# A change to a kernel

A Trainium2 kernel in raw Bass. Each change is traced through the code before it is run; then its result is given, and at the end why.

## The inputs

From the reference program:

~~~python
kernel_name = 'mk_adj_resnorm_d2_adj_r2_a21315'
_drawn_inputs = setup_inputs
def setup_inputs(seed: int=0):
    np.random.seed(seed)
    _w = jnp.asarray
    def _rec_inputs():
        import jax
        import jax.numpy as jnp
        _gk = jax.random.key(seed)
        x = -0.000929 + 1 * jax.random.normal(jax.random.fold_in(_gk, 1), (4096, 128), jnp.float32)
        _a = jax.random.bernoulli(jax.random.fold_in(_gk, 2), 0.000976562, (4096, 4096))
        _af = _a.astype(jnp.float32)
        adj = _af
        return (x, adj)
    x, adj = _rec_inputs()
    def _L0_gnn_setup():
        import jax, jax.numpy as jnp
        import numpy as np
        N, D = (4096, 128)
        EDGE_PROB = 0.005
        COS_EPS = 1e-08
        key = jax.random.key(seed)
        kx, ka = jax.random.split(key)
        x = jax.random.normal(kx, (N, D), dtype=jnp.float32)
        adj = (jax.random.uniform(ka, (N, N)) < EDGE_PROB).astype(jnp.float32)
        return {'t': jnp.float32(0.0), 'x': x, 'adj': adj, 'alpha': jnp.float32(0.5), 'beta': jnp.float32(1.0)}
    _L0_gnn_all = _L0_gnn_setup()
    _L0_gnn_in = {k: v for k, v in _L0_gnn_all.items() if k in ('t', 'alpha', 'beta')}
    del _L0_gnn_all
    def _L1_gnn_setup():
        import jax, jax.numpy as jnp
        import numpy as np
        N = 8192
        IN_DIM = 128
        OUT_DIM = 128
        key = jax.random.key(seed)
        k1, k2, k3 = jax.random.split(key, 3)
        X = jax.random.normal(k1, (N, IN_DIM), dtype=jnp.float32)
        adjm = jax.random.uniform(k2, (N, N), dtype=jnp.float32)
        stdv = float(np.sqrt(2.0 / (IN_DIM + OUT_DIM)))
        weights = jax.random.uniform(k3, (IN_DIM, OUT_DIM), dtype=jnp.float32, minval=-stdv, maxval=stdv)
        return {'X': X, 'adjm': adjm, 'weights': weights}
    _L1_gnn_all = _L1_gnn_setup()
    _L1_gnn_in = {k: v for k, v in _L1_gnn_all.items() if k in ('weights',)}
    del _L1_gnn_all
    return {'x': x, 'adj': adj, 'L0_gnn_t': _L0_gnn_in['t'], 'L0_gnn_alpha': _L0_gnn_in['alpha'], 'L0_gnn_beta': _L0_gnn_in['beta'], 'L1_gnn_weights': _L1_gnn_in['weights']}
def setup_inputs(seed=0):
    import zlib
    import numpy as np
    out = dict(_drawn_inputs(seed))
    spreads = {}
    factors = {}
    for name, (base, spread) in spreads.items():
        noise = np.random.default_rng([zlib.crc32(name.encode()), seed]).standard_normal(out[name].shape)
        drawn = base * np.exp(spread * noise) if base else spread * noise
        out[name] = jnp.asarray(drawn.astype(out[name].dtype))
    for name, factor in factors.items():
        out[name] = (out[name] * factor).astype(out[name].dtype)
    return out
~~~

## The kernel

This version passes the check below. Parts that the changes do not touch are left out, as marked.

~~~python
from contextlib import ExitStack
import concourse.bass as bass
from concourse import mybir
ALU = mybir.AluOpType
ACT = mybir.ActivationFunctionType
AX = mybir.AxisListType
F32 = mybir.dt.float32
F16 = mybir.dt.float16
F8 = mybir.dt.float8e4
U8 = mybir.dt.uint8
U16 = mybir.dt.uint16
U32 = mybir.dt.uint32
I32 = mybir.dt.int32
P = 128
K = 2
BANK = 512
BYTE_TOP = (128, 8)
BYTE_F8_BITS = 0x40404040
BYTE_F8 = 2.0
XN_SCALE = 64.0
E_SCALE = 4096.0
X_SCALE = 4096.0
X1_SCALE = 256.0
LN_EPS = 1e-5
MIN_NORM = 1e-8
LOWEST = -3.0e38
def two_layer_gnn(nc, x, adj, alpha, beta, weights, out):
    N, D = x.shape
    R = N // P
    G = 4
    B = R // K
    Q = R // G
    CH = 1024
    C = N // CH
    TC = CH // P
    H = N // BANK
    TH = BANK // P
    LAG = 3
    TB = 4
    EXP_ORDER = (2, 3, 0, 1)
    ATTEND_ORDER = (0, 4, 1, 5, 2, 6, 3, 7)
    SLOT = (0, 2, 1, 3)
    FIRST_EXP = (0, 2, 3, 1)
    LAST_EXP = (0, 2, 3, 1)
    LATE_ATTEND = (0, 4, 5, 1, 2, 6, 7, 3)
    W = CH // 4
    assert D == P and C == 4 and H == 8 and R == 32 and Q == 8
    with ExitStack() as ctx:
        def sb(name, shape, dt):
            return ctx.enter_context(nc.sbuf_tensor(name, shape, dt))
        def psum(name, shape, dt):
            return ctx.enter_context(nc.psum_tensor(name, shape, dt))
        def sem(name):
            return ctx.enter_context(nc.semaphore(name))
        packT = sb("packT", [P, R // 2 * W], U32)
        stage = sb("stage", [P, G, C * W], U32)
        land = sb("land", [P, 2, C, CH], F32)
        x_keep = sb("x_keep", [P, R, D], F32)
        adj_bytes = sb("adj_bytes", [P, 2, N], U8)
        x_parts = sb("x_parts", [P, R, 2 * D], F16)
        xn_parts = sb("xn_parts", [P, 2, N], F16)
        xn_signed = sb("xn_signed", [P, 2, 2, P], F16)
        y_parts = sb("y_parts", [P, R, 2, D], F16)
        scores = sb("scores", [P, 2, N], F32)
        u = sb("u", [P, R, D], F32)
        eT_parts = sb("eT_parts", [P, TB, 2, BANK], F16)
        e_parts = sb("e_parts", [P, 2, 2, CH], F16)
        eTx = sb("eTx", [P, 2, 2, 2 * TC, P], F16)
        ident = sb("ident", [P, P], F32)
        col = sb("col", [P, 30], F32)
        packed = sb("packed", [P, 2, W], U32)
        norm2 = sb("norm2", [P, R, 2], F32)
        norm = sb("norm", [P, R], F32)
        norm_r = sb("norm_r", [P, R], F32)
        deg = sb("deg", [P, C, R], F32)
        deg_unit = sb("deg_unit", [P, C, 2], F32)
        dis = sb("dis", [P, R], F32)
        dis_out = sb("dis_out", [P, R], F32)
        cmax = sb("cmax", [P, 2, H], F32)
        csum = sb("csum", [P, 2, C], F32)
        stats = sb("stats", [P, G, 6], F32)
        mv = sb("mv", [P, G, 2], F32)
        std = sb("std", [P, G], F32)
        def c(n):
            return col[:, n:n + 1]
        alpha_c, beta_c, e_alpha, sigma, _, abs_beta = (c(n) for n in range(6))
        neg_max = [c(6), c(29)]
        total, r_total, gain = (c(n) for n in range(7, 10))
        attn_scale, x_up, dif_scale, _, _, eps_c = (c(n) for n in range(10, 16))
        great, pow2, rpow2 = c(16), c(18), c(20)
        sign_beta, top = c(24), c(25)
        table_loads = [c(26), c(27), c(28)]
        rstd = sb("rstd", [P, G], F32)
        ps_s = psum("ps_s", [P, 2, BANK], F32)
        ps_e = psum("ps_e", [P, 4, BANK], F32)
        ps_acc = psum("ps_acc", [P, BANK], F32)
        ps_at = psum("ps_at", [P, BANK], F32)
        x_loaded = [sem(f"x_loaded{q}") for q in range(C)]
        small_loaded = sem("small_loaded")
        eps_set = sem("eps_set")
        w_loaded = sem("w_loaded")
        land_full = [[sem(f"land_full{q}_{i}") for i in range(C)] for q in range(2)]
        ident_zero = sem("ident_zero")
        ident_done = sem("ident_done")
        squares_done = sem("squares_done")
        norms2_done = sem("norms2_done")
        root_done = sem("root_done")
        floor_set = sem("floor_set")
        dve_step = sem("dve_step")
        rnorm_done = sem("rnorm_done")
        xn_done = [sem(f"xn_done{q}") for q in range(C)]
        xnt_turned = sem("xnt_turned")
        xnt_hi = sem("xnt_hi")
        xnt_lo = sem("xnt_lo")
        sign_done = sem("sign_done")
        signed = sem("signed")
        top_done = sem("top_done")
        great_done = sem("great_done")
        great_turned = sem("great_turned")
        top_found = sem("top_found")
        great_spread = sem("great_spread")
        scales_done = sem("scales_done")
        alpha_exp = sem("alpha_exp")
        sigma_done = sem("sigma_done")
        x_scaled = sem("x_scaled")
        x_hi = sem("x_hi")
# ... lines 127 to 163 left out
        x1_hi = sem("x1_hi")
        x1_lo = sem("x1_lo")
        z_done = sem("z_done")
        z_kept = sem("z_kept")
        zw_done = sem("zw_done")
        out_done = sem("out_done")
        relu_done = sem("relu_done")
        out_stored = sem("out_stored")
        x_v = x.rearrange("(b p k) d -> p b (k d)", p=P, k=K)
        out_v = out.rearrange("(g b p k) d -> g p b (k d)", b=G // K, p=P, k=K)
        adj_v = adj.rearrange("(g b p k) j -> g b k p j", b=G // K, p=P, k=K)
        u_b = u[:, :, :].rearrange("p (b k) d -> p b (k d)", k=K)
        x_b = x_keep[:, :, :].rearrange("p (b k) d -> p b (k d)", k=K)
        late = scores[:, 0, :]
        wts = late[:, 2 * BANK:2 * BANK + P]
        zT = late[:, 0:2 * BANK].rearrange("p (a i) -> p a i", a=2)
        early = scores[:, 1, :]
        zw_ps = [ps_acc, ps_at]
        attn_ps = [ps_acc[:, :], ps_e[:, 3, :]]
        sum_ps = [ps_s[:, 0, :], ps_s[:, 1, :], ps_e[:, 2, :], ps_e[:, 3, :]]
        ones = eT_parts[0:1, 1, 1, 0:2 * P].bitcast(F32)
        mean = [mv[:, n, 0:1] for n in range(G)]
        var = [mv[:, n, 1:2] for n in range(G)]
        words = [adj_bytes[:, q, :].bitcast(U32).rearrange("p (i w) -> p i w", i=C) for q in range(2)]
        packed_half = [packed[:, m, :].bitcast(U16) for m in range(2)]
        stages = [land[:, 0, :, :].bitcast(U32), stage[:, :, :]]
        quads8 = [a.bitcast(F8).rearrange("p n (b i k) -> p b k n i", b=B, k=K) for a in stages]
        stage8 = [stage[:, n, :].bitcast(F8).rearrange("p (b i k) -> p b i k", b=B, k=K) for n in range(G)]
        def score_bank(h, start):
            return ps_e[:, h - 2 if h < 4 else h - 4, :] if start and h % 4 >= 2 else ps_s[:, h % 2, :]
        block = ctx.enter_context(nc.Block())
        @block.sync
        def _(sp):
            for q in range(C):
                sp.dma_start(x_b[:, 4 * q:4 * q + 4, :], x_v[:, 4 * q:4 * q + 4, :]).then_inc(x_loaded[q], 16)
            def land_piece(b, k, i):
                sp.dma_start(land[:, k % 2, i, :],
                             adj_v[b, k // K, k % K, :, i * CH:(i + 1) * CH]).then_inc(land_full[k % 2][i], 16)
            def turn_adj(m, q):
                sp.wait_ge(packed_done, 2 * m + 2)
                sp.dma_start_transpose(packT[:, bass.ds(m * W, W)].bitcast(U16).rearrange("p (a i) -> p a i", i=P),
                                       packed_half[q]).wait_op(x_loaded[0], 16, "sem-ge").then_inc(adj_turned, 16)
            def turn_ex(r, q, n):
                sp.wait_ge(ex_lo, 2 * r + (n + 1))
                sp.dma_start_transpose(eTx[:, q, n, :, :],
                                       e_parts[:, n, :, :].rearrange("p a j -> p (a j)")).wait_op(
                                           x_loaded[0], 16, "sem-ge").then_inc(ex_turned[n], 16)
            sp.dma_start(beta_c, beta.rearrange("(a o) -> a o", o=1).to_broadcast([P, 1])).then_inc(small_loaded, 16)
            sp.dma_start(alpha_c, alpha.rearrange("(a o) -> a o", o=1).to_broadcast([P, 1])).then_inc(small_loaded, 16)
            for k in range(G):
                for i in range(C):
                    if k >= 2:
                        sp.wait_ge(cast_done, (k - 2) * C + i + 1)
                    land_piece(0, k, i)
                    if k == G - 1 and i == 2:
                        turn_ex(0, 0, 0)
            turn_ex(0, 0, 1)
            turn_ex(1, 1, 0)
            turn_adj(0, 0)
            def turn(b, k):
                r, q = b * G + (k - (G - 1)), 1 - k % 2
                turn_ex(r, q, 1)
                for i in range(C):
                    sp.wait_ge(cast_done, b * (G * C) + ((k - 2) * C + i + 1))
                    land_piece(b, k, i)
                if q == 0:
                    turn_adj(b * 2 + (k // 2 - 1), 1 - k // 2)
                turn_ex(r + 1, 1 - q, 0)
            for k in range(G):
                turn(1, k)
            with sp.Fori(2, Q) as b:
                for k in range(G):
                    turn(b, k)
            for r in range(R - G + 1, R):
                turn_ex(r, r % 2, 1)
                if r < R - 1:
                    turn_ex(r + 1, (r + 1) % 2, 0)
            turn_adj(R // 2 - 1, 1)
            sp.wait_ge(e_turned, R * TB)
            sp.wait_ge(ex_lo, 2 * R)
            sp.dma_start(wts, weights).then_inc(w_loaded, 16)
            with sp.Fori(0, Q - 1) as g:
                sp.wait_ge(out_done, g * G + G)
                sp.dma_start(out_v[g], u_b[:, bass.ds(g * 2, 2), :]).then_inc(out_stored, 16)
            for b in range(2):
                sp.wait_ge(out_done, R - 2 + 2 * b)
                sp.dma_start(out_v[Q - 1, :, b, :], u_b[:, B - 2 + b, :]).then_inc(out_stored, 16)
            sp.wait_ge(out_stored, 16 * (Q + 1))
        @block.gpsimd
        def _(pool):
            nc.gpsimd.memset(ones, 1.0)
            nc.gpsimd.memset(ident[:, :], 0.0).then_inc(ident_zero, 1)
            pool.wait_ge(ident_zero, 1)
            nc.gpsimd.affine_select(out=ident[:, :], in_=ident[:, :], compare_op=ALU.not_equal, fill=1.0, base=0,
                                    pattern=[[-1, P]], channel_multiplier=1).then_inc(ident_done, 1)
            def unit_rows(q):
                pool.wait_ge(rnorm_done, q + 1)
                nc.gpsimd.tensor_tensor(
                    early[:, q * CH:(q + 1) * CH].rearrange("p (r d) -> p r d", d=D), x_keep[:, q * TC:(q + 1) * TC, :],
                    norm_r[:, q * TC:(q + 1) * TC].unsqueeze(2).to_broadcast([P, TC, D]),
                    ALU.mult).then_inc(xn_done[q], 1)
            def sign_block(r, q, j, first=False):
                if not first:
                    pool.wait_ge(s_done, r * H - H)
                nc.gpsimd.tensor_tensor(xn_signed[:, q, :, :], xn_parts[:, :, bass.ds(r * P + (SLOT[j] - j) * P, P)],
                                        sign_beta.unsqueeze(2).to_broadcast([P, 2, P]), ALU.mult).then_inc(signed, 1)
            def pack(r, q, m, s, first=False):
                pool.wait_ge(cast_done, r * C + C)
                if q == 0:
                    if not first:
                        pool.wait_ge(adj_turned, m * 16 - 16)
                    nc.gpsimd.tensor_tensor(packed[:, s, :], words[q][:, 0, :], words[q][:, 1, :],
                                            ALU.add).then_inc(pack_step, 1)
                    pool.wait_ge(pack_step, m * 5 + 1)
                    nc.gpsimd.tensor_tensor(packed[:, s, :], packed[:, s, :], words[q][:, 2, :],
                                            ALU.add).then_inc(pack_step, 1)
                    pool.wait_ge(pack_step, m * 5 + 2)
                else:
                    pool.wait_ge(packed_done, r)
                    for i in range(C - 1):
                        nc.gpsimd.tensor_tensor(packed[:, s, :], packed[:, s, :], words[q][:, i, :],
                                                ALU.add).then_inc(pack_step, 1)
                        pool.wait_ge(pack_step, m * 5 + (3 + i))
                nc.gpsimd.tensor_tensor(packed[:, s, :], packed[:, s, :], words[q][:, 3, :],
                                        ALU.add).then_inc(packed_done, 1)
            def ex_high(r, q, n, first=False, place=0):
                pool.wait_ge(exp_done, r * C + (n + 1 + place))
                if not first:
                    pool.wait_ge(ex_turned[n], r * 16)
                nc.gpsimd.tensor_scalar(e_parts[:, n, 0, :], scores[:, q, (n + 2) * CH:(n + 3) * CH], E_SCALE, 1.0,
                                        ALU.mult, ALU.mult).wait_op(sign_done, 1, "sem-ge").then_inc(ex_hi, 1)
            def x_high(q):
                nc.gpsimd.tensor_scalar(x_parts[:, q * TC:(q + 1) * TC, 0:D], x_keep[:, q * TC:(q + 1) * TC, :], x_up, 1.0,
                                        ALU.mult, ALU.mult).then_inc(x_hi, 1)
            def x_split(q, n):
                nc.gpsimd.tensor_scalar(u[:, q * TC:(q + 1) * TC, :], x_keep[:, q * TC:(q + 1) * TC, :], x_up, 1.0,
                                        ALU.mult, ALU.mult).then_inc(x_scaled, 1)
                x_high(q)
                pool.wait_ge(x_scaled, n + 1)
                pool.wait_ge(x_hi, q + 1)
                nc.gpsimd.tensor_tensor(x_parts[:, q * TC:(q + 1) * TC, D:2 * D], u[:, q * TC:(q + 1) * TC, :],
                                        x_parts[:, q * TC:(q + 1) * TC, 0:D], ALU.subtract).then_inc(x_lo, 1)
            def minus_x(q):
                pool.wait_ge(x_lo, 3)
                nc.gpsimd.tensor_scalar(u[:, q * TC:(q + 1) * TC, :], x_keep[:, q * TC:(q + 1) * TC, :], sigma, -1.0,
                                        ALU.mult, ALU.mult).then_inc(u_init, 1)
# ... lines 310 to 328 left out
            for i in range(C):
                for q in range(2):
                    nc.gpsimd.memset(deg_unit[:, i, q:q + 1], 1.0 / (BYTE_TOP[q] >> i)).then_inc(deg_step, 1)
            pool.wait_ge(sigma_done, 1)
            minus_x(0)
# ... lines 334 to 339 left out
            def two_rows(r, m, s):
                sign_block(r + 2, 0, 2 - 2 * s)
                pack(r + 1, 1, m, s)
                ex_high(r + 1, 1, 0)
                ex_high(r + 1, 1, 1)
                sign_block(r + 3, 1, 3 - 2 * s)
                pack(r + 2, 0, m + 1, 1 - s)
                ex_high(r + 2, 0, 0)
                ex_high(r + 2, 0, 1)
# ... lines 349 to 360 left out
            deg_q = deg[:, :, :].rearrange("p c (m q) -> p c m q", q=2)
            nc.gpsimd.tensor_tensor(deg_q, deg_q, deg_unit[:, :, :].unsqueeze(2).to_broadcast([P, C, R // 2, 2]),
                                    ALU.mult).then_inc(deg_step, 1)
            pool.wait_ge(deg_step, 2 * C + 1)
            nc.gpsimd.tensor_tensor(deg[:, 0:2, :], deg[:, 0:2, :], deg[:, 2:4, :], ALU.add).then_inc(deg_step, 1)
            pool.wait_ge(deg_step, 2 * C + 2)
            nc.gpsimd.tensor_tensor(dis[:, :], deg[:, 0, :], deg[:, 1, :], ALU.add).then_inc(deg_step, 1)
            pool.wait_ge(deg_step, 2 * C + 3)
            nc.gpsimd.tensor_scalar(dis[:, :], dis[:, :], 1.0, 1.0, ALU.mult, ALU.max).then_inc(deg_done, 1)
            ex_high(R - 2, 0, 0)
            ex_high(R - 2, 0, 1)
            pack(R - 1, 1, R // 2 - 1, 1)
            pool.wait_ge(dis_done, 1)
            def y_rows(q):
                y_q = x_keep[:, q * TC:(q + 1) * TC, :]
                nc.gpsimd.tensor_tensor(y_q, y_q, norm_r[:, q * TC:(q + 1) * TC].unsqueeze(2).to_broadcast([P, TC, D]),
                                        ALU.mult).then_inc(y_done, 1)
            y_rows(0)
            y_rows(1)
            y_rows(2)
            ex_high(R - 1, 1, 0, place=1)
            ex_high(R - 1, 1, 1, place=1)
            y_rows(3)
        @block.scalar
        def _(act):
            def squares(q):
                act.wait_ge(x_loaded[q], 16)
                nc.scalar.activation(early[:, q * CH:(q + 1) * CH],
                                     x_keep[:, q * TC:(q + 1) * TC, :].rearrange("p r d -> p (r d)"),
                                     ACT.Square).then_inc(squares_done, 1)
            def block_squares(q, a):
                if a == 0:
                    act.wait_ge(floor_set, 1)
                    act.wait_ge(x_loaded[q], 16)
                for r in range(q * TC + a * TC // 2, q * TC + (a + 1) * TC // 2):
                    ins = nc.scalar.activation(early[:, r * P:(r + 1) * P], x_keep[:, r, :], ACT.Square,
                                               accum_out=norm2[:, r, 0:1])
                if a == 1:
                    ins.then_inc(squares_done, 1)
            def norm_root(q):
                act.wait_ge(norms2_done, q + 1)
                nc.scalar.activation(norm[:, q * TC:(q + 1) * TC], norm[:, q * TC:(q + 1) * TC], ACT.Sqrt,
                                     scale=1.0 / (XN_SCALE * XN_SCALE)).then_inc(root_done, 1)
            def cast(r, q, i, first=False):
                if not first:
                    act.wait_ge(packed_done, r - 1)
                act.wait_ge(land_full[q][i], r * 8 + (16 - 8 * q))
                nc.scalar.activation(adj_bytes[:, q, i * CH:(i + 1) * CH], land[:, q, i, :], ACT.Copy,
                                     scale=float(BYTE_TOP[q] >> i), accum_out=deg[:, i, bass.ds(r, 1)]).then_inc(cast_done, 1)
            act.wait_ge(eps_set, 1)
            nc.scalar.activation(table_loads[0], eps_c, ACT.Sqrt)
            def turned_high(g):
                act.wait_ge(xnt_turned, g + 1)
                nc.scalar.activation(xn_parts[:, 0, g * BANK:(g + 1) * BANK], ps_e[:, g % 4, :],
                                     ACT.Copy).then_inc(xnt_hi, 1)
            squares(0)
            squares(1)
            norm_root(0)
            squares(2)
            norm_root(1)
            block_squares(3, 0)
            turned_high(0)
            norm_root(2)
            block_squares(3, 1)
            turned_high(1)
            norm_root(3)
            turned_high(2)
            turned_high(3)
            cast(0, 0, 0, first=True)
            turned_high(4)
            turned_high(5)
            turned_high(6)
            turned_high(7)
            cast(0, 0, 1, first=True)
            nc.scalar.activation(table_loads[0], eps_c, ACT.Exp)
            cast(0, 0, 2, first=True)
            cast(0, 0, 3, first=True)
            cast(1, 1, 0, first=True)
            cast(1, 1, 1, first=True)
            def exps(r, q, i, order=EXP_ORDER):
                if i == order[0]:
                    act.wait_ge(max_done, r + 1)
                piece = scores[:, q, i * CH:(i + 1) * CH]
                nc.scalar.activation(piece, piece, ACT.Exp, bias=neg_max[q], scale=abs_beta,
                                     accum_out=csum[:, q, i:i + 1]).then_inc(exp_done, 1)
            def e_high(r, b, first=False, order=ATTEND_ORDER):
                act.wait_ge(e_turned, r * TB + (b + 1))
                if not first:
                    act.wait_ge(attn_part, r * H + (order.index(b) + 1 - H))
                nc.scalar.activation(eT_parts[:, b, 0, :], ps_e[:, b % 2, :], ACT.Copy,
                                     scale=E_SCALE).then_inc(e_hi, 1)
            def row(r, q, order=ATTEND_ORDER):
                for h in range(H):
                    if h % 2 == 0:
                        e_high(r, h // 2, order=order)
                    if h < C:
                        cast(r + 2, q, h)
                    else:
                        exps(r + 1, 1 - q, EXP_ORDER[h - C])
# ... lines 460 to 468 left out
            e_high(0, 3, first=True)
            act.wait_ge(small_loaded, 32)
            nc.scalar.activation(e_alpha, alpha_c, ACT.Exp, scale=-1.0).then_inc(alpha_exp, 1)
            cast(2, 0, 0)
# ... lines 473 to 483 left out
            def y_high(q):
                act.wait_ge(y_done, q + 1)
                nc.scalar.activation(y_parts[:, q * TC:(q + 1) * TC, 0, :], x_keep[:, q * TC:(q + 1) * TC, :],
                                     ACT.Copy).then_inc(y_hi, 1)
            e_high(R - 2, 0)
            e_high(R - 2, 1)
            act.wait_ge(deg_done, 1)
            nc.scalar.activation(dis[:, :], dis[:, :], ACT.Sqrt).then_inc(deg_root, 1)
            nc.scalar.activation(table_loads[1], eps_c, ACT.Exp)
# ... lines 493 to 507 left out
            def root(r, n):
                act.wait_ge(var_done, r + 1)
                nc.scalar.activation(std[:, n:n + 1], var[n], ACT.Sqrt, bias=eps_c).then_inc(std_done, 1)
            def x1_high(r):
                act.wait_ge(x1_done, r + 1)
                nc.scalar.activation(x_parts[:, r, 0:D], u[:, r, :], ACT.Copy, scale=X1_SCALE).then_inc(x1_hi, 1)
            def step(r, n, first=False):
                root(r, n % 2)
                if not first:
                    x1_high(r - 1)
# ... lines 518 to 523 left out
            def keep_z(j, rows):
                act.wait_ge(z_done, j + 1)
                if j >= 2:
                    act.wait_ge(zw_done, j - 1)
                nc.scalar.activation(zT[:, j % 2, 0:rows * P], ps_s[:, j % 2, 0:rows * P], ACT.Copy,
                                     scale=1.0 / (BYTE_F8 * X1_SCALE)).then_inc(z_kept, 1)
            def roots(j, rows):
                act.wait_ge(var_done, R + j + 1)
                nc.scalar.activation(std[:, 0:rows], mv[:, 0:rows, 1], ACT.Sqrt, bias=eps_c).then_inc(std_done, 1)
            keep_z(0, G)
            for j in range(1, Q - 1):
                keep_z(j, G)
                roots(j - 1, G)
            keep_z(Q - 1, 2)
            roots(Q - 2, G)
            keep_z(Q, 2)
            roots(Q - 1, 2)
            roots(Q, 2)
        @block.vector
        def _(dve):
            steps = [0]
            def link(ins):
                steps[0] += 1
                ins.then_inc(dve_step, 1)
                dve.wait_ge(dve_step, steps[0])
            nc.vector.memset(eps_c, LN_EPS).then_inc(eps_set, 1)
            nc.vector.memset(top, 0.0)
            nc.vector.memset(norm2[:, :, 1:2], MIN_NORM * MIN_NORM).then_inc(floor_set, 1)
            def norms2(q):
                dve.wait_ge(squares_done, q + 1)
                if q < C - 1:
                    link(nc.vector.tensor_reduce(norm2[:, q * TC:(q + 1) * TC, 0],
                                                 early[:, q * CH:(q + 1) * CH].rearrange("p (r d) -> p r d", d=D),
                                                 AX.X, ALU.add))
                nc.vector.tensor_reduce(norm[:, q * TC:(q + 1) * TC], norm2[:, q * TC:(q + 1) * TC, :], AX.X,
                                        ALU.max).then_inc(norms2_done, 1)
            def rnorm(q):
                dve.wait_ge(root_done, q + 1)
                nc.vector.reciprocal(norm_r[:, q * TC:(q + 1) * TC], norm[:, q * TC:(q + 1) * TC]).then_inc(rnorm_done, 1)
            def xnt_low(g):
                dve.wait_ge(xnt_hi, g + 1)
                nc.vector.tensor_tensor(xn_parts[:, 1, g * BANK:(g + 1) * BANK], ps_e[:, g % 4, :],
                                        xn_parts[:, 0, g * BANK:(g + 1) * BANK], ALU.subtract).then_inc(xnt_lo, 1)
            norms2(0)
            rnorm(0)
            norms2(1)
            rnorm(1)
            norms2(2)
            rnorm(2)
            xnt_low(0)
            norms2(3)
            rnorm(3)
            xnt_low(1)
            nc.vector.tensor_reduce(great, norm[:, :], AX.X, ALU.max).then_inc(great_done, 1)
            dve.wait_ge(small_loaded, 32)
            link(nc.vector.tensor_scalar(sign_beta, beta_c, 0.0, 2.0, ALU.is_ge, ALU.mult))
            link(nc.vector.tensor_scalar(sign_beta, sign_beta, -1.0, None, ALU.add))
            nc.vector.tensor_scalar(abs_beta, beta_c, sign_beta, None, ALU.mult).then_inc(sign_done, 1)
            xnt_low(2)
            xnt_low(3)
            dve.wait_ge(great_turned, 1)
            nc.vector.tensor_reduce(top[0:1, :], ps_at[0:1, 0:P], AX.X, ALU.max).then_inc(top_found, 1)
            xnt_low(4)
            dve.wait_ge(great_spread, 1)
            link(nc.vector.tensor_scalar(pow2, ps_at[:, 2 * P:2 * P + 1], 1e-30, 1e30, ALU.max, ALU.min))
            link(nc.vector.tensor_scalar(pow2.bitcast(I32), pow2.bitcast(I32), 0x7F800000, None, ALU.bitwise_and))
            link(nc.vector.reciprocal(rpow2, pow2))
            nc.vector.tensor_scalar(x_up, rpow2, X_SCALE / XN_SCALE, None, ALU.mult).then_inc(scales_done, 1)
            xnt_low(5)
            def mask(r, q, h, start=False):
# ... lines 594 to 606 left out
            def row_max(r, q):
                dve.wait_ge(scores_done, r * H + H)
                nc.vector.tensor_reduce(top, cmax[:, q, :], AX.X, ALU.max, negate=True).then_inc(top_done, 1)
                dve.wait_ge(top_done, r + 1)
                nc.vector.tensor_scalar(neg_max[q], top, abs_beta, None, ALU.mult).then_inc(max_done, 1)
            def e_low(r, b):
                dve.wait_ge(e_hi, r * TB + (b + 1))
                nc.vector.scalar_tensor_tensor(eT_parts[:, b, 1, :], ps_e[:, b % 2, :], E_SCALE,
                                               eT_parts[:, b, 0, :], ALU.mult, ALU.subtract).then_inc(e_lo, 1)
            def ex_low(r, q, n):
                dve.wait_ge(ex_hi, 2 * r + (n + 1))
                nc.vector.scalar_tensor_tensor(e_parts[:, n, 1, :], scores[:, q, (n + 2) * CH:(n + 3) * CH], E_SCALE,
                                               e_parts[:, n, 0, :], ALU.mult, ALU.subtract).then_inc(ex_lo, 1)
            def attn_add(r, q):
                dve.wait_ge(attn_part, r * H + H)
                dve.wait_ge(total_done, 3 * r + 3)
                nc.vector.scalar_tensor_tensor(u[:, r, :], attn_ps[q][:, 0:D], gain, u[:, r, :],
                                               ALU.mult, ALU.add).then_inc(u_half, 1)
                dve.wait_ge(u_half, r + 1)
                nc.vector.scalar_tensor_tensor(u[:, r, :], attn_ps[q][:, D:2 * D], gain, u[:, r, :],
                                               ALU.mult, ALU.add).then_inc(attn_read, 1)
            def total_step(r, q, n, start=False):
                if n == 0:
# ... lines 630 to 634 left out
                else:
# ... lines 636 to 638 left out
                    ins = nc.vector.tensor_scalar(gain, r_total, attn_scale, None, ALU.mult)
                ins.then_inc(total_done, 1)
            def x_low(q):
                dve.wait_ge(x_hi, q + 1)
                nc.vector.scalar_tensor_tensor(x_parts[:, q * TC:(q + 1) * TC, D:2 * D], x_keep[:, q * TC:(q + 1) * TC, :],
                                               x_up, x_parts[:, q * TC:(q + 1) * TC, 0:D],
                                               ALU.mult, ALU.subtract).then_inc(x_lo_dve, 1)
# ... lines 646 to 682 left out
            def stage_block(r, n, pieces=range(C), to=1):
                for i in pieces:
                    up = 6 - ((3 if n % 2 else 7) - i)
                    nc.vector.tensor_scalar(stages[to][:, bass.ds(n, 1), i * W:(i + 1) * W],
                                            packT[:, bass.ds(r * P + (-P if n % 2 else 0), W)].unsqueeze(1), abs(up),
                                            BYTE_F8_BITS, ALU.logical_shift_left if up >= 0 else ALU.logical_shift_right,
                                            ALU.bitwise_and).then_inc(staged, 1)
            def degrees():
                dve.wait_ge(deg_root, 1)
                link(nc.vector.reciprocal(dis[:, :], dis[:, :]))
                nc.vector.tensor_scalar(norm_r[:, :], dis[:, :], x_up, None, ALU.mult).then_inc(dis_done, 1)
                nc.vector.tensor_scalar(dis_out[:, :], dis[:, :], dif_scale, None, ALU.mult).then_inc(dis_done, 1)
            def y_low(q):
                dve.wait_ge(y_hi, q + 1)
                nc.vector.tensor_tensor(y_parts[:, q * TC:(q + 1) * TC, 1, :], x_keep[:, q * TC:(q + 1) * TC, :],
                                        y_parts[:, q * TC:(q + 1) * TC, 0, :], ALU.subtract).then_inc(y_lo, 1)
            def row(r, q, second=False, spread=None):
                for h in range(H):
                    if h < C:
# ... lines 702 to 762 left out
            def head0(r, n, first=False):
                ps = sum_ps[n] if first else ps_e[:, n, :]
                nc.vector.scalar_tensor_tensor(u[:, r, :], ps[:, 0:D], dis_out[:, bass.ds(r, 1)], u[:, r, :],
                                               ALU.mult, ALU.add).then_inc(hi_added, 1)
                dve.wait_ge(hi_added, r + 1)
                nc.vector.scalar_tensor_tensor(u[:, r, :], ps[:, D:2 * D], dis_out[:, bass.ds(r, 1)], u[:, r, :],
                                               ALU.mult, ALU.add).then_inc(sums_read, 1)
                dve.wait_ge(sums_read, r + 1)
                nc.vector.bn_stats(stats[:, n % 2, :], u[:, r, :]).wait_op(sign_done, 1, "sem-ge").then_inc(bn_done, 1)
                dve.wait_ge(bn_done, r + 1)
                nc.vector.bn_aggr(mv[:, n % 2, :], stats[:, n % 2, :]).wait_op(sign_done, 1, "sem-ge").then_inc(var_done, 1)
            def x1_norm(r, q):
                dve.wait_ge(std_done, r + 1)
                nc.vector.reciprocal(rstd[:, q:q + 1], std[:, q:q + 1]).then_inc(rstd_done, 1)
                dve.wait_ge(rstd_done, r + 1)
                nc.vector.tensor_scalar(u[:, r, :], u[:, r, :], mean[q], rstd[:, q:q + 1], ALU.subtract,
                                        ALU.mult).then_inc(x1_done, 1)
            def x1_low(r):
                dve.wait_ge(x1_hi, r + 1)
                nc.vector.scalar_tensor_tensor(x_parts[:, r, D:2 * D], u[:, r, :], X1_SCALE, x_parts[:, r, 0:D],
                                               ALU.mult, ALU.subtract).then_inc(x1_lo, 1)
            def step(r, n, ahead, lag=2, first=False, to=1):
                if to == 0:
                    stage_block(ahead, n, to=0)
                dve.wait_ge(rows_done, r + 1)
                if to == 1:
                    stage_block(ahead, n)
                head0(r, n, first)
                if lag >= 1:
                    x1_norm(r - 1, (n + 1) % 2)
                if lag >= 2:
                    x1_low(r - 2)
# ... lines 795 to 804 left out
            def relu_add(j, r, rows):
                dve.wait_ge(zw_done, j + 1)
                nc.vector.scalar_tensor_tensor(u[:, r:r + rows, :], zw_ps[j % 2][:, 0:rows * P].rearrange(
                    "p (n d) -> p n d", d=D), 0.0, u[:, r:r + rows, :], ALU.max, ALU.add).then_inc(relu_done, 1)
                dve.wait_ge(relu_done, j + 1)
                for n in range(rows):
                    nc.vector.bn_stats(stats[:, n, :], u[:, r + n, :]).then_inc(bn_done, 1)
                for n in range(rows):
                    dve.wait_ge(bn_done, R + r + n + 1)
                    ins = nc.vector.bn_aggr(mv[:, n, :], stats[:, n, :])
                ins.then_inc(var_done, 1)
            def x2_norm(j, r, rows):
                dve.wait_ge(std_done, R + j + 1)
                nc.vector.reciprocal(rstd[:, 0:rows], std[:, 0:rows]).then_inc(rstd_done, 1)
                dve.wait_ge(rstd_done, R + j + 1)
                for n in range(rows):
                    nc.vector.tensor_scalar(u[:, r + n, :], u[:, r + n, :], mean[n], rstd[:, n:n + 1], ALU.subtract,
                                            ALU.mult).then_inc(out_done, 1)
            for n in range(G):
                stage_block(G + n, n)
            for j in range(1, Q):
                relu_add(j - 1, (j - 1) * G, G)
                if j < Q - 1:
                    dve.wait_ge(z_done, j)
                    for n in range(G):
                        stage_block((j + 1) * G + n, n, to=(j + 1) % 2)
                x2_norm(j - 1, (j - 1) * G, G)
            relu_add(Q - 1, R - G, 2)
            x2_norm(Q - 1, R - G, 2)
            relu_add(Q, R - 2, 2)
            x2_norm(Q, R - 2, 2)
        @block.tensor
        def _(pe):
            pe.wait_ge(ident_done, 1)
            def keep_busy(n):
                for _ in range(n):
                    nc.tensor.matmul(ps_acc[:, 0:P], ident[:, :], ident[:, :], start=True, stop=True)
            keep_busy(24)
            def turn_rows(g):
                pe.wait_ge(xn_done[g // 2], 1)
                if g >= 4:
                    pe.wait_ge(xnt_lo, g - 3)
                for n in range(TH):
                    t = TH * g + SLOT[n]
                    ins = nc.tensor.transpose(ps_e[:, g % 4, n * P:(n + 1) * P], early[:, t * P:(t + 1) * P],
                                              ident[:, :])
                ins.then_inc(xnt_turned, 1)
            def cosines(r, q, h, start=False):
                if start:
                    pe.wait_ge(xnt_lo, max(h + 1, 6) if h >= 2 else h + 1)
                if h == 0:
                    pe.wait_ge(signed, r + 1)
                if start and h in (4, 5):
                    pe.wait_ge(scores_done, h - 3)
                elif not start:
                    pe.wait_ge(scores_done, r * H + (h - 1))
                o = h * BANK
                for part, other in ((0, 0), (0, 1), (1, 0)):
                    ins = nc.tensor.matmul(score_bank(h, start), xn_signed[:, q, part, :], xn_parts[:, other, o:o + BANK],
                                           start=(part == 0 and other == 0), stop=(part == 1))
                ins.then_inc(s_done, 1)
            def turn_e(r, q, b, start=False, order=EXP_ORDER):
                if b % 2 == 0:
                    pe.wait_ge(exp_done, r * C + (order.index(b // 2) + 1))
                if not (start and b < 2):
                    pe.wait_ge(e_lo, r * TB + (b - 1))
                for n in range(TH):
                    t = TH * b + n
                    ins = nc.tensor.transpose(ps_e[:, b % 2, n * P:(n + 1) * P], scores[:, q, t * P:(t + 1) * P],
                                              ident[:, :])
                ins.then_inc(e_turned, 1)
            def attend(r, q, k, start=False, early=False, order=ATTEND_ORDER):
                b = order[k]
                if b < TB:
                    pe.wait_ge(e_lo, r * TB + (b + 1))
                else:
                    pe.wait_ge(ex_turned[b // 2 - 2], r * 16 + 16)
                if k == 0 and not early:
                    pe.wait_ge(attn_read, r - 1)
                if start:
                    if b % 2 == 0:
                        pe.wait_ge(*((x_lo, 1), (x_lo_dve, 1), (x_lo, 2), (x_lo, 3))[b // 2])
                for n in range(TH):
                    t, slot = TH * b + SLOT[n], TH * (b % 2) + n
                    if b < TB:
                        hi, lo = (eT_parts[:, b, a, n * P:(n + 1) * P] for a in range(2))
                    else:
                        hi, lo = (eTx[:, q, b // 2 - 2, a * TC + slot, :] for a in range(2))
                    nc.tensor.matmul(attn_ps[q][:, 0:2 * D], hi, x_parts[:, t, :],
                                     start=(k == 0 and n == 0), stop=(k == H - 1 and n == TH - 1),
                                     skip_group_check=True)
                    ins = nc.tensor.matmul(attn_ps[q][:, 0:D], lo, x_parts[:, t, 0:D],
                                           start=False, stop=(k == H - 1 and n == TH - 1), skip_group_check=True)
                ins.then_inc(attn_part, 1)
            y_tiles = [y_parts[:, t, :, :] for t in range(R)]
            def sums(r, i):
                if i == 0:
                    pe.wait_ge(staged, r * C + C)
                if r == 0:
                    pe.wait_ge(y_lo, i + 1)
                for t in range(i * TC, (i + 1) * TC):
                    ins = nc.tensor.matmul(sum_ps[r][:, 0:2 * D], stage8[r][:, t // K, :, t % K], y_tiles[t],
                                           start=(t == 0), stop=(t == R - 1))
                if i == C - 1:
                    ins.then_inc(rows_done, 1)
            def row(r, q, second=False):
                for h in range(H):
                    if h % 2 == 0:
                        turn_e(r, q, h // 2)
                    if h < C:
                        cosines(r + 1, 1 - q, h + C)
                    else:
                        cosines(r + 2, q, h - C)
                    if h >= LAG:
                        attend(r, q, h - LAG, early=second)
                    else:
                        attend(r - 1, 1 - q, h + H - LAG, second, order=range(H) if second else ATTEND_ORDER)
            turn_rows(0)
            turn_rows(1)
            keep_busy(3)
            turn_rows(2)
            turn_rows(3)
            keep_busy(5)
            turn_rows(4)
            turn_rows(5)
            pe.wait_ge(great_done, 1)
            nc.tensor.transpose(ps_at[0:1, 0:P], great, ident[:, :]).then_inc(great_turned, 1)
            keep_busy(3)
            pe.wait_ge(top_found, 1)
            nc.tensor.matmul(ps_at[:, 2 * P:2 * P + 1], ones, top[0:1, :],
                             start=True, stop=True).then_inc(great_spread, 1)
            turn_rows(6)
            turn_rows(7)
            for h in range(H):
                cosines(0, 0, h, start=True)
            def first_attend(k):
                attend(0, 0, k, start=True, early=True, order=range(H))
            cosines(1, 1, 0)
            cosines(1, 1, 1)
            keep_busy(3)
            turn_e(0, 0, 0, True, FIRST_EXP)
            turn_e(0, 0, 1, True, FIRST_EXP)
# ... lines 947 to 976 left out
            def late_attend(k):
                attend(R - 2, 0, k, order=LATE_ATTEND)
# ... lines 979 to 988 left out
            def last_attend(k):
                attend(R - 1, 1, k, order=range(H))
            def first_sums(i):
                for r in range(G - 1):
                    sums(r, i)
# ... lines 994 to 1007 left out
            def whole_row(r, n):
                pe.wait_ge(staged, r * C + C)
                pe.wait_ge(sums_read, r + (1 - G))
                for t in range(R):
                    b, k = t // K, t % K
                    ins = nc.tensor.matmul(ps_e[:, n, 0:2 * D], stage8[n][:, b, :, k], y_tiles[t],
                                           start=(t == 0), stop=(t == R - 1))
                    if t == 0:
                        ins.wait_op(ident_done, 1, "sem-ge")
                ins.then_inc(rows_done, 1)
            def z_w(j, q, rows, reuse=True):
                pe.wait_ge(z_kept, j + 1)
                if reuse:
                    pe.wait_ge(relu_done, j - 1)
                for n in range(rows):
                    ins = nc.tensor.matmul(zw_ps[q][:, n * P:(n + 1) * P], zT[:, q, n * P:(n + 1) * P], wts,
                                           start=True, stop=True)
                ins.then_inc(zw_done, 1)
            def z_rows(j, q, quad, n, rows, reuse=True, turn=None, first=False):
                pe.wait_ge(staged, quad * (G * C) + (R * C + G * C))
                if reuse:
                    pe.wait_ge(z_kept, j - 1)
                for t in range(R):
# ... lines 1031 to 1035 left out
                    for part in range(2):
# ... lines 1037 to 1039 left out
                        if t == 0 and part == 0:
                            ins.wait_op(ident_done, 1, "sem-ge")
                    if t == R // 4 and turn:
                        turn()
                ins.then_inc(z_done, 1)
            pe.wait_ge(attn_read, R)
            for i in range(C):
# ... lines 1047 to 1060 left out
_INS = ["x", "adj", "L0_gnn_alpha", "L0_gnn_beta", "L1_gnn_weights"]
def kernel(**inputs):
# ... lines 1063 to 1068 left out
    for name in _INS:
        a = _np.ascontiguousarray(inputs[name])
        arrays[f"in_{name}"] = a
        args.append(nc.dram_tensor(f"in_{name}", a.shape, _mybir.dt.from_np(a.dtype), kind="ExternalInput").ap())
    res = nc.dram_tensor("out_0", (4096, 128), _mybir.dt.float32, kind="ExternalOutput").ap()
# ... lines 1074 to 1077 left out
~~~

## The check

Each version is built for the chip and then run in the instruction-level simulator with its race detector on. The run must end, and the outputs must be finite and agree with the reference within bounds. A version can fail by a data race, a semaphore race, a deadlock, NaN or inf, wrong values, a read of memory that it has not written, or a refusal by the build. The simulator fills memory that was never written with NaN and refuses most reads of bytes that still belong to an earlier tile.

## Change 1, to the kernel above

~~~diff
--- before.py
+++ after.py
@@ -69,7 +69,6 @@
         ident = sb("ident", [P, P], F32)
         col = sb("col", [P, 30], F32)
         packed = sb("packed", [P, 2, W], U32)
-        norm2 = sb("norm2", [P, R, 2], F32)
         norm = sb("norm", [P, R], F32)
         norm_r = sb("norm_r", [P, R], F32)
         deg = sb("deg", [P, C, R], F32)
@@ -89,6 +88,7 @@
         attn_scale, x_up, dif_scale, _, _, eps_c = (c(n) for n in range(10, 16))
         great, pow2, rpow2 = c(16), c(18), c(20)
         sign_beta, top = c(24), c(25)
+        one = c(13)
         table_loads = [c(26), c(27), c(28)]
         rstd = sb("rstd", [P, G], F32)
         ps_s = psum("ps_s", [P, 2, BANK], F32)
@@ -102,10 +102,12 @@
         land_full = [[sem(f"land_full{q}_{i}") for i in range(C)] for q in range(2)]
         ident_zero = sem("ident_zero")
         ident_done = sem("ident_done")
+        one_set = sem("one_set")
+        raw_turned = sem("raw_turned")
+        norms_summed = sem("norms_summed")
         squares_done = sem("squares_done")
         norms2_done = sem("norms2_done")
         root_done = sem("root_done")
-        floor_set = sem("floor_set")
         dve_step = sem("dve_step")
         rnorm_done = sem("rnorm_done")
         xn_done = [sem(f"xn_done{q}") for q in range(C)]
@@ -179,6 +181,7 @@
         zT = late[:, 0:2 * BANK].rearrange("p (a i) -> p a i", a=2)
         early = scores[:, 1, :]
         zw_ps = [ps_acc, ps_at]
+        norm_ps = ps_at[:, 3 * P:3 * P + R]
         attn_ps = [ps_acc[:, :], ps_e[:, 3, :]]
         sum_ps = [ps_s[:, 0, :], ps_s[:, 1, :], ps_e[:, 2, :], ps_e[:, 3, :]]
         ones = eT_parts[0:1, 1, 1, 0:2 * P].bitcast(F32)
@@ -252,6 +255,7 @@
         @block.gpsimd
         def _(pool):
             nc.gpsimd.memset(ones, 1.0)
+            nc.gpsimd.memset(one, 1.0).then_inc(one_set, 1)
             nc.gpsimd.memset(ident[:, :], 0.0).then_inc(ident_zero, 1)
             pool.wait_ge(ident_zero, 1)
             nc.gpsimd.affine_select(out=ident[:, :], in_=ident[:, :], compare_op=ALU.not_equal, fill=1.0, base=0,
@@ -383,20 +387,10 @@
             y_rows(3)
         @block.scalar
         def _(act):
-            def squares(q):
-                act.wait_ge(x_loaded[q], 16)
-                nc.scalar.activation(early[:, q * CH:(q + 1) * CH],
-                                     x_keep[:, q * TC:(q + 1) * TC, :].rearrange("p r d -> p (r d)"),
+            def raw_squares(g):
+                act.wait_ge(raw_turned, g + 1)
+                nc.scalar.activation(u[:, TH * g:TH * g + TH, :].rearrange("p n d -> p (n d)"), ps_s[:, g % 2, :],
                                      ACT.Square).then_inc(squares_done, 1)
-            def block_squares(q, a):
-                if a == 0:
-                    act.wait_ge(floor_set, 1)
-                    act.wait_ge(x_loaded[q], 16)
-                for r in range(q * TC + a * TC // 2, q * TC + (a + 1) * TC // 2):
-                    ins = nc.scalar.activation(early[:, r * P:(r + 1) * P], x_keep[:, r, :], ACT.Square,
-                                               accum_out=norm2[:, r, 0:1])
-                if a == 1:
-                    ins.then_inc(squares_done, 1)
             def norm_root(q):
                 act.wait_ge(norms2_done, q + 1)
                 nc.scalar.activation(norm[:, q * TC:(q + 1) * TC], norm[:, q * TC:(q + 1) * TC], ACT.Sqrt,
@@ -413,15 +407,18 @@
                 act.wait_ge(xnt_turned, g + 1)
                 nc.scalar.activation(xn_parts[:, 0, g * BANK:(g + 1) * BANK], ps_e[:, g % 4, :],
                                      ACT.Copy).then_inc(xnt_hi, 1)
-            squares(0)
-            squares(1)
+            raw_squares(0)
+            raw_squares(1)
+            raw_squares(2)
             norm_root(0)
-            squares(2)
+            raw_squares(3)
             norm_root(1)
-            block_squares(3, 0)
+            raw_squares(4)
+            raw_squares(5)
             turned_high(0)
             norm_root(2)
-            block_squares(3, 1)
+            raw_squares(6)
+            raw_squares(7)
             turned_high(1)
             norm_root(3)
             turned_high(2)
@@ -548,15 +545,10 @@
                 dve.wait_ge(dve_step, steps[0])
             nc.vector.memset(eps_c, LN_EPS).then_inc(eps_set, 1)
             nc.vector.memset(top, 0.0)
-            nc.vector.memset(norm2[:, :, 1:2], MIN_NORM * MIN_NORM).then_inc(floor_set, 1)
             def norms2(q):
-                dve.wait_ge(squares_done, q + 1)
-                if q < C - 1:
-                    link(nc.vector.tensor_reduce(norm2[:, q * TC:(q + 1) * TC, 0],
-                                                 early[:, q * CH:(q + 1) * CH].rearrange("p (r d) -> p r d", d=D),
-                                                 AX.X, ALU.add))
-                nc.vector.tensor_reduce(norm[:, q * TC:(q + 1) * TC], norm2[:, q * TC:(q + 1) * TC, :], AX.X,
-                                        ALU.max).then_inc(norms2_done, 1)
+                dve.wait_ge(norms_summed, q + 1)
+                nc.vector.tensor_scalar(norm[:, q * TC:(q + 1) * TC], norm_ps[:, q * TC:(q + 1) * TC],
+                                        MIN_NORM * MIN_NORM, None, ALU.max).then_inc(norms2_done, 1)
             def rnorm(q):
                 dve.wait_ge(root_done, q + 1)
                 nc.vector.reciprocal(norm_r[:, q * TC:(q + 1) * TC], norm[:, q * TC:(q + 1) * TC]).then_inc(rnorm_done, 1)
@@ -839,7 +831,22 @@
             def keep_busy(n):
                 for _ in range(n):
                     nc.tensor.matmul(ps_acc[:, 0:P], ident[:, :], ident[:, :], start=True, stop=True)
-            keep_busy(24)
+            keep_busy(8)
+            def turn_raw(g):
+                pe.wait_ge(x_loaded[g // 2], 16)
+                if g >= 2:
+                    pe.wait_ge(squares_done, g - 1)
+                for n in range(TH):
+                    ins = nc.tensor.transpose(ps_s[:, g % 2, n * P:(n + 1) * P], x_keep[:, TH * g + n, :], ident[:, :])
+                ins.then_inc(raw_turned, 1)
+            def sum_norms(g):
+                if g == 0:
+                    pe.wait_ge(one_set, 1)
+                pe.wait_ge(squares_done, g + 1)
+                for t in range(TH * g, TH * g + TH):
+                    ins = nc.tensor.matmul(norm_ps[:, t:t + 1], u[:, t, :], one, start=True, stop=True)
+                if g % 2 == 1:
+                    ins.then_inc(norms_summed, 1)
             def turn_rows(g):
                 pe.wait_ge(xn_done[g // 2], 1)
                 if g >= 4:
@@ -919,12 +926,31 @@
                         attend(r, q, h - LAG, early=second)
                     else:
                         attend(r - 1, 1 - q, h + H - LAG, second, order=range(H) if second else ATTEND_ORDER)
+            turn_raw(0)
+            turn_raw(1)
+            keep_busy(2)
+            sum_norms(0)
+            turn_raw(2)
+            sum_norms(1)
+            turn_raw(3)
+            keep_busy(2)
+            sum_norms(2)
+            sum_norms(3)
+            keep_busy(3)
             turn_rows(0)
             turn_rows(1)
-            keep_busy(3)
+            turn_raw(4)
+            turn_raw(5)
+            keep_busy(2)
+            sum_norms(4)
+            sum_norms(5)
+            turn_raw(6)
+            turn_raw(7)
             turn_rows(2)
             turn_rows(3)
-            keep_busy(5)
+            sum_norms(6)
+            sum_norms(7)
+            keep_busy(3)
             turn_rows(4)
             turn_rows(5)
             pe.wait_ge(great_done, 1)
~~~

### Trace

1. The diff, hunk by hunk.
- `norm2` removed from SBUF.
- `one = c(13)` added, a column of `col`.
- Semaphores `one_set`, `raw_turned`, `norms_summed` added; `floor_set` removed.
- `norm_ps = ps_at[:, 384:416]`, inside the single bank of `ps_at`.
- GpSimd: memset of `one`, increments `one_set`.
- ScalarE: `squares` and `block_squares` replaced by `raw_squares(g)`, which reads `ps_s[:, g % 2, :]` and writes `u[:, 4g:4g+4, :]`; new call order.
- VectorE: floor memset removed; `norms2(q)` waits on `norms_summed` and reads `norm_ps[:, 8q:8q+8]`.
- TensorE: `turn_raw(g)` transposes `x_keep` tiles into `ps_s`; `sum_norms(g)` writes `norm_ps[:, t:t+1]`; new call order; `keep_busy` counts changed.

2. Is column 13 free, and are the new operands legal? In the unpacking of `range(10, 16)`, columns 13 and 14 go to `_`, so no name owns column 13. `sum_norms(0)` waits on `one_set >= 1`, and later sums follow in the same stream. The transposes are fp32 in and out, [128,128] into a slice of one bank. The sum matmul has lhsT `u[:, t, :]` [128,128], rhs [128,1] and output [128,1], all fp32. ScalarE and VectorE each take one PSUM input. All of these fit their engines.

3. Are the values the same? `turn_raw` gives ps[d, p] = x_keep[p, t, d]. The square lands as u[d, t, p], and lhsT.T @ one gives out[p] = the sum over d of x². Column t of `norm_ps` matches `norm[:, t]`. The max against `MIN_NORM * MIN_NORM` replaces the old floor column. Each matmul has `start=True`, which clears bits but not data, so earlier columns survive. The arithmetic holds.

4. Is the `ps_s` handoff ordered? `raw_squares(g)` waits on `raw_turned >= g + 1`. `turn_raw(g)` for g >= 2 waits on `squares_done >= g - 1`:
- g=2, bank 0: needs 1, which is `raw_squares(0)`, the last reader of bank 0.
- g=5, bank 1: needs 4, which is `raw_squares(3)`.
- g=7, bank 1: needs 6, which is `raw_squares(5)`.

The first `cosines` write comes after `sum_norms(7)`, which waited on `squares_done >= 8`. `turn_raw` also takes over the `x_loaded[g // 2]` wait of the removed blocks. `unit_rows(q)` inherits it through `norms_summed`, `norms2_done`, `root_done` and `rnorm_done`. Each bank has one user at a time.

5. Does the new order deadlock? Counters, followed by hand:
- TensorE `turn_raw(0)`, `turn_raw(1)`; ScalarE `raw_squares(0)`, `raw_squares(1)`.
- TensorE `sum_norms(0)`, `turn_raw(2)`, `sum_norms(1)` gives `norms_summed` = 1; then `turn_raw(3)`.
- ScalarE `raw_squares(2)`, then `norm_root(0)`, met by `norms2(0)`; then `raw_squares(3)`.
- `sum_norms(2)` and `sum_norms(3)` need 3 and 4; `norms_summed` = 2; `norms2(1)` and `norm_root(1)` run.
- `turn_rows(0)` and `turn_rows(1)` need `xn_done[0]`, which follows `rnorm(0)`.
- `turn_raw(4)`, `turn_raw(5)` need 3 and 4; `raw_squares(4)`, `raw_squares(5)`; `sum_norms(5)` gives 3.
- `turn_raw(6)`, `turn_raw(7)` need 5 and 6. `turned_high(0)` has `xnt_turned` = 2. `norm_root(2)` follows `norms2(2)`.
- `turn_rows(2)`, `turn_rows(3)` need `xn_done[1]`; `sum_norms(7)` gives 4; `norms2(3)` follows `xnt_low(0)`, met by `turned_high(0)`.

The calls of `unit_rows` lie in lines left out. On the printed lines every wait is reachable.

6. Does TensorE write the `ps_at` bank while VectorE reads it? `norms_summed` orders the write of columns 8q..8q+7 before `norms2(q)`. The question is the next writes into the same bank.
- `norms2(0)` is released by `sum_norms(1)` and reads columns 384..391, all 128 partitions.
- The next TensorE write is `sum_norms(2)`, columns 392..395, all 128 partitions. Its wait is `squares_done >= 3`.
- `squares_done` = 3 comes from `raw_squares(2)`, whose only wait is `raw_turned >= 3`. ScalarE issues it before `norm_root(0)`, the first instruction that waits on `norms2_done`.
- The TensorE waits between `sum_norms(1)` and `sum_norms(2)` are `x_loaded[1]` and `squares_done >= 2`. Neither depends on `norms2(0)`.

No chain leads from `norms2(0)` to `sum_norms(2)`, nor back. The bytes are disjoint, but the Trainium skill, "PSUM — Partial Sum Buffer", states that two engines on one bank and quadrant collide even at different columns, and that the guard must be by bank and quadrant, not by address. In time the small VectorE read may well finish first. No semaphore forces that, so this pair is unordered.

7. The later trips of the same question.
- `sum_norms(3)` waits on `squares_done >= 4`, from `raw_squares(3)`. This is issued after the wait `norms2_done >= 1` in `norm_root(0)`, so it follows `norms2(0)`.
- `sum_norms(4)` needs 5, from `raw_squares(4)`, behind `norm_root(1)` and `norms2_done >= 2`. It follows `norms2(1)`.
- `sum_norms(6)` needs 7, from `raw_squares(6)`, behind `norm_root(2)`. It follows `norms2(2)`.
- The transpose of `great` into `ps_at[0:1, 0:P]` waits on `great_done`, which follows `rnorm(3)`, `root_done >= 4` and `norms2(3)`.

Every later trip has a `norm_root` between the read and the next write. Only g=2 lacks it, because `raw_squares(2)` stands ahead of `norm_root(0)`.

8. Is `u` safe as scratch? It is new as a ScalarE target and a TensorE source, last read in `sum_norms(7)`. The next writers are `x_split` and `minus_x` on GpSimd. `x_split` uses `x_up`, produced with `scales_done` after `great_spread`, a matmul issued after `sum_norms(7)`. The Trainium skill, "TensorE: Matmul & The Clock Gate", states that matmuls start and end in program order, so that increment covers the reads. The wait on `scales_done` in front of `x_split` is in lines left out. `minus_x` waits on `x_lo >= 3`, which comes from `x_split`. The printed lines raise no fault here.

9. Removed accesses and neighbours. `early` no longer holds squares, so `unit_rows` is its first writer, and `turn_rows` waits on `xn_done`. `floor_set` loses both its increment and its wait. The memset of `one` touches a column no neighbouring GpSimd instruction reads. `keep_busy` writes `ps_acc`, a different bank, with no reader this early. Space shrinks by `norm2`; semaphores grow by two net.

10. Weighing. Values, operand legality and progress hold on the printed lines. One pair is left without order on every schedule: the TensorE writes of `sum_norms(2)` into `ps_at` against the VectorE read in `norms2(0)`, same bank, same quadrants, different columns. It arises early, ahead of anything else doubtful. A detector that compared bytes only would let it through, which is the remaining chance of a pass. The check counts a PSUM bank conflict as a race, so the forecast is a data race on the `ps_at` bank.

Verdict before the run: it fails with a data race (chance of passing: 17 in 100).

### Result

The version failed with a data race.

~~~text
PsumBankConflict: PSUM bank conflict (core 0): DVE READ(ps_at) and the earlier PE WRITE(ps_at) both use PSUM bank 7, partitions 0-31, and nothing orders them: the earlier instruction is PE instruction #40 and engine DVE is only synchronized with PE instructions through #30.
Prior Instruction I-3433 :  PE Matmult out=[dt.float32@ps_at_set+395:[[512, 128], [1, 1]]] in=[dt.float32@col_set+13:[[30, 128], [1, 1]], dt.float32@u_set+1408:[[4096, 128], [1, 128]]] start_tensor_calc=True stop_tensor_calc=True tile_size=(128, 128) tile_position=(0, 0) 
Current Instruction I-1271 : DVE TensorScalarPtr wait:S[norms_summed]>=1 out=[dt.float32@norm_set:[[32, 128], [1, 8]]] in=[dt.float32@ps_at_set+384:[[512, 128], [1, 8]], 0.00000000000000010000000000000001] op0=AluOpType.max reverse0=False op1=AluOpType.bypass reverse1=False apply_transpose=False is_tensor_scalar_addr=False is_scalar_tensor_tensor=False is_tensor_tensor_scan=False negate_second_output=False  update:S[norms2_done]++1
~~~

## Trying a fix

Step 6 found it. The PE write at `ps_at_set+395` is column 384 + 11, the last matmul of `sum_norms(2)`. The DVE read at `ps_at_set+384`, behind `norms_summed` >= 1, is `norms2(0)`. A direct wait on `norms2_done` in `sum_norms` orders them.

~~~diff
--- before.py
+++ after.py
@@ -843,4 +843,6 @@
                 if g == 0:
                     pe.wait_ge(one_set, 1)
+                if g >= 2:
+                    pe.wait_ge(norms2_done, g // 2)
                 pe.wait_ge(squares_done, g + 1)
                 for t in range(TH * g, TH * g + TH):
~~~

`sum_norms(2)` and `sum_norms(3)` now follow `norms2(0)`; later pairs follow `norms2(1)` and `norms2(2)`. Each such read needs only the preceding `norms_summed` count and roots whose squares TensorE has already fed, so no cycle arises. `norms2_done` has one incrementing engine, and no space is added. The remaining risk is a hidden fault in left-out lines, likely around `u` reuse by GpSimd or the rounding of the new sums. Chance of passing: 85 in 100.

The patched version passed the check.

The run confirms that the added wait orders the bank's writes and reads enough for the check; the patched version was not run on a chip. It cures the fault and gives up only the overlap of `sum_norms(2)` with `norms2(0)`. For g = 3 to 7 it restates an order that the `norm_root` waits gave, so the run does not prove those trips need it.

## Why change 1 failed

The deciding rule is in the Trainium skill, "PSUM — Partial Sum Buffer": a guard goes by bank and quadrant, so disjoint columns protect nothing. Before the change no guard was needed here: the squares and their sums stayed in SBUF, and TensorE first wrote `ps_at` after `great_done`.

A chip is exposed too (not run): if the two overlap in time, that page gives a `PSUM_COLLISION` error and possibly wrong data read into `norm`.

The trace in hindsight. The trace reached the real cause, and step 6 decided it. The result settles the doubt in step 10: for two engines in PSUM the detector compares bank and quadrant, not bytes only. Steps 5 and 8 rested on left-out lines (the calls of `unit_rows`, the wait ahead of `x_split`); the patched version keeps that issue order and the use of `u` as scratch, and it passed, so the simulator finds no deadlock or race there. The trace named no second fault, and the run showed none.

To carry over. When a change has one engine fill a PSUM bank in batches while another engine reads other columns of it, check for each batch that a semaphore chain orders the write and the read, from the read to the write or from the write to the read; disjoint columns in one bank and quadrant give no protection.
